# Conditioned feed-forward, gated recurrence and top-one expert layer over a sequence

A Trainium2 kernel in raw Bass, and a series of changes to it. Each change is traced through the code, then its result is given.

The kernel walks 128 time steps in K = 8 blocks of 16, with N = 256 columns per block. In block k, PE runs the recurrence of that block and fits between its products the feed-forward of block k + 1, the expert layer of block k - 1 and the pre-activation of block k + 2. ACT applies Sigmoid, Tanh, Erf and Relu, DVE forms products and the high and low parts of operands, and both read sums from PSUM banks named R, ZH, F, O and L. Counting semaphores such as `cand_mm`, `keep_made` and `res_made` order the engines. `keep_streaming` adds matmuls whose results nobody reads, into bank halves that are free at that step.

## The inputs

The reference program's inputs, by name, type and shape:

~~~text
x: float32 [16, 128, 128]
fside_Bx1x1024x16_0: float32 [16, 1, 128, 16]
cond_1024: float32 [16, 128]
L0_cond_W: float32 [128, 128]
L0_cond_fc_bias: float32 [128]
L0_ffn_W1: float32 [512, 128]
L0_ffn_b1: float32 [512]
L0_ffn_W2: float32 [128, 512]
L0_ffn_b2: float32 [128]
L1_cond_Wxz: float32 [128, 128]
L1_cond_bxz: float32 [128]
L1_cond_Whz: float32 [128, 128]
L1_cond_bhz: float32 [128]
L1_cond_Wxr: float32 [128, 128]
L1_cond_bxr: float32 [128]
L1_cond_Whr: float32 [128, 128]
L1_cond_bhr: float32 [128]
L1_cond_Wxh: float32 [128, 128]
L1_cond_bxh: float32 [128]
L1_cond_Whh: float32 [128, 128]
L1_cond_bhh: float32 [128]
L1_cond_Whq: float32 [128, 128]
L1_cond_bhq: float32 [128]
L1_ffn_router_w: float32 [32, 128]
L1_ffn_router_b: float32 [32]
L1_ffn_weights1: float32 [32, 128, 32]
L1_ffn_bias1: float32 [32, 32]
L1_ffn_weights2: float32 [32, 32, 128]
L1_ffn_bias2: float32 [32, 128]
~~~

## The kernel

This version passes the check below. Parts that the changes do not touch are left out, as marked.

~~~python
import math
from contextlib import ExitStack
import numpy as np
import concourse.bass as bass
from concourse import mybir
F32 = mybir.dt.float32
BF16 = mybir.dt.bfloat16
F16 = mybir.dt.float16
ALU = mybir.AluOpType
ACT = mybir.ActivationFunctionType
AX = mybir.AxisListType
B, T, C = 16, 128, 128
R = 16
FF = 4 * C
NF = FF // C
E, HE = 32, 32
NE = E * HE // 128
STEPS = 16
K = T // STEPS
N = STEPS * B
EPS = 1e-5
HIDDEN_AT = [6 + c for c in range(8)]
LAST_HIDDEN_AT = [4, 5, 6, 7, 9, 10, 11, 12]
FIRST_LATE = 6
LOW_RANK_SCALE = 1.0 / (C * R)
G = B // 2
ROOT_HALF = math.sqrt(0.5)
MASK_BIAS = 128 + 2 * E
OFF = 1e30
NZ = 2
V_COND, V_B1, V_B2, V_BHQ = 0, B, B + NF, 1 + B + NF
V_BLOCK = V_BHQ + 1
V_SELECT = V_BLOCK + B // 2
NV = V_SELECT + B
WARM_UP, WARM_LATER, WARM_LAST = 24, 6, 10
KEEP_PASSES = 3
FIRST_BEFORE = (4, 4, 2, 2, 2, 0, 2, 2, 4, 2, 2, 4, 0, 0, 3, 3)
FIRST_BEHIND = (3, 5, 5, 2, 4, 3, 3, 2, 4, 2, 0, 2, 0, 0, 0, 3)
WHR, WHZ, WHH, WXR, WXZ, WXH, WHQ = range(7)
GATES = 3
def cols(k, n=N):
    return slice(k * n, (k + 1) * n)
def build(nc, xsT, first, second, ffn, gru, gate_bias, consts, expand, router,
          w1, w2, bias1, bias2, outT):
    ctx = ExitStack()
    with ctx:
        def sb(name, shape, dt=F32):
            return ctx.enter_context(nc.sbuf_tensor(name, shape, dt))
        def bank(name):
            return ctx.enter_context(nc.psum_tensor(name, [128, 512], F32))
        def sem(name):
            return ctx.enter_context(nc.semaphore(name))
# ... lines 53 to 136 left out
        def xs(n):
            return x_first if n == 0 else xs_sb[:, cols(n)]
# ... lines 139 to 143 left out
        def low_ps(n, half):
            bank = F_bank[1] if n == 0 and half == 0 else L_bank
            return bank[:, half * 128:half * 128 + 128]
        def pre_ps(n):
            return [O_bank[:, 0:N], R_bank[1][:, 0:N]][n] if n < 2 else R_bank[(n - 1) % 2][:, N:2 * N]
# ... lines 149 to 188 left out
        def hist_col(par, t):
            if t < 0:
                par, t = 1 - par, STEPS - 1
            return hist[:, par, t * B:(t + 1) * B]
        @block.sync
        def _(sp):
# ... lines 195 to 210 left out
            for f in range(K - 1):
                sp.wait_ge(res_made, f + 1)
                sp.dma_start(outT[:, cols(f)], res[:, f % 2, :]).then_inc(out_sent, 16)
                sp.wait_ge(out_sent, 16 * f + 16)
# ... lines 215 to 220 left out
        def _(pool):
            pool.dma_start(const_sb[:], consts).then_inc(const_in, 16)
            nc.gpsimd.memset(ones[:], 1.0).then_inc(ones_set, 1)
            nc.gpsimd.memset(ones16[:], 1.0).then_inc(ones_set, 1)
            nc.gpsimd.memset(expand_off[:], 0.0).then_inc(off_set, 1)
            t_t, t_s = nc.gpsimd.tensor_tensor, nc.gpsimd.tensor_scalar
            pool.wait_ge(off_set, 1)
            pool.wait_ge(second_in, 16)
            t_s(pre_rows[:], pre_bias_sb, 0.0, None, ALU.add).then_inc(pre_rows_made, 1)
            pool.wait_ge(pre_rows_made, 1)
            t_t(pre_rows[32:64, :], pre_bias_sb[32:64, :], pre_rows[32:64, :], ALU.subtract).then_inc(pre_rows_made, 1)
            pool.wait_ge(pre_rows_made, 2)
            pool.wait_ge(gb_in, 16)
            t_s(gbias[:], gb_sb[:], 0.0, None, ALU.add).then_inc(gbias_step, 1)
            pool.wait_ge(gbias_step, 1)
            t_t(gbias[32:64, :], gb_sb[32:64, :], gbias[32:64, :], ALU.subtract).then_inc(gbias_step, 1)
            pool.wait_ge(gbias_step, 2)
            for w in range(2):
                pool.wait_ge(wq_made, 2 * w + 2)
                t_s(wq16[:, w, :], wq[:, w, :], 0.0, None, ALU.add).then_inc(wq16_made, 1)
            pool.wait_ge(wq16_made, 2)
            pool.wait_ge(const_in, 16)
            t_s(ident[:], const_sb[:, 0:128], 0.0, None, ALU.add).then_inc(ident_made, 1)
            pool.wait_ge(router_in, 16)
            t_s(router_hi[:], router_sb[:, 0, :], 0.0, None, ALU.add).then_inc(router_hi_made, 1)
            pool.wait_ge(router_hi_made, 1)
            t_t(router_lo[:], router_sb[:, 0, :], router_hi[:], ALU.subtract).then_inc(router_lo_made, 1)
            t_s(router_rows[:], router_sb[:, 1, :], 0.0, None, ALU.add).then_inc(router_lo_made, 1)
            pool.wait_ge(router_lo_made, 2)
            t_t(router_rows[32:64, :], router_sb[32:64, 1, :], router_rows[32:64, :],
                ALU.subtract).then_inc(router_lo_made, 1)
            pool.wait_ge(router_lo_made, 3)
            pool.wait_ge(b1_in, 16)
            t_s(b1part[:, 0, :], b1_sb[:], 0.0, None, ALU.add).then_inc(b1_step, 1)
            pool.wait_ge(b1_step, 1)
            t_t(b1res[:, 0, :], b1_sb[:], b1part[:, 0, :], ALU.subtract).then_inc(b1_step, 1)
            pool.wait_ge(b1_step, 2)
            t_s(b1part[:, 1, :], b1res[:, 0, :], 0.0, None, ALU.add).then_inc(b1_step, 1)
            pool.wait_ge(b1_step, 3)
            t_t(b1res[:, 1, :], b1res[:, 0, :], b1part[:, 1, :], ALU.subtract).then_inc(b1_step, 1)
            pool.wait_ge(b1_step, 4)
            t_s(b1part[:, 2, :], b1res[:, 1, :], 0.0, None, ALU.add).then_inc(b1_step, 1)
            pool.wait_ge(b1_step, 5)
            pool.wait_ge(b2_in, 16)
            t_s(b2part[:, 0, :], b2_sb[:], 0.0, None, ALU.add).then_inc(b2_step, 1)
            pool.wait_ge(b2_step, 1)
            t_t(b2res[:, 0, :], b2_sb[:], b2part[:, 0, :], ALU.subtract).then_inc(b2_step, 1)
            pool.wait_ge(b2_step, 2)
            t_s(b2part[:, 1, :], b2res[:, 0, :], 0.0, None, ALU.add).then_inc(b2_step, 1)
            pool.wait_ge(b2_step, 3)
            t_t(b2res[:, 1, :], b2res[:, 0, :], b2part[:, 1, :], ALU.subtract).then_inc(b2_step, 1)
            pool.wait_ge(b2_step, 4)
            t_s(b2part[:, 2, :], b2res[:, 1, :], 0.0, None, ALU.add).then_inc(b2_step, 1)
        @block.scalar
        def _(act):
# ... lines 276 to 284 left out
            def first_relu(half, j):
                act.wait_ge(first_hid_mm, NF * half + j + 1)
                at = slice(half * 128, half * 128 + 128)
                nc.scalar.activation(hid_first[:, j, at], F_bank[j % 2][:, at], ACT.Relu,
                                     bias=vec[:, V_B1 + j:V_B1 + j + 1], scale=0.5).then_inc(first_relu_made, 1)
            def ffn_relu_high(n, j):
                act.wait_ge(ffn_hid_mm, (n - 1) * NF + j + 1)
                nc.scalar.activation(hid_hi[:, j, :], F_bank[j % 2][:, 0:N], ACT.Relu,
                                     bias=vec[:, V_B1 + j:V_B1 + j + 1], scale=0.5).then_inc(ffn_hi, 1)
            def y_high(q):
                act.wait_ge(whq_mm, q + 1)
                nc.scalar.activation(y_hi[:], F_bank[1][:, 0:N], ACT.Identity,
                                     bias=vec[:, V_BHQ:V_BHQ + 1]).then_inc(y_hi_made, 1)
            def turned_masks(q):
                act.wait_ge(turn_mm, q + 1)
                nc.scalar.activation(mask[:], maskT_ps[:], ACT.Identity,
                                     bias=const_sb[:, MASK_BIAS:MASK_BIAS + 1]).then_inc(masks_made, 1)
            def expert_high(q, c):
                act.wait_ge(exp_hid_mm, q * NE + c + 1)
                if c >= 4:
                    act.wait_ge(exp_out_mm, q * NE + c - 3)
                nc.scalar.activation(hid_hi[:, c % 4, :], F_bank[c % 2][:, 0:N], ACT.Relu).then_inc(exp_hi, 1)
            def x1_high(n):
                act.wait_ge(x1_made, n + 1)
                nc.scalar.copy(x1_hi[:], x1[:, cols(n)]).then_inc(x1_hi_made, 1)
            def error_function(n):
                act.wait_ge(pre_mm, n + 1)
                nc.scalar.activation(erf[:], pre_ps(n), ACT.Erf, scale=ROOT_HALF).then_inc(erf_made, 1)
            def g_high(n):
                act.wait_ge(g_made, 2 * n + 2)
                nc.scalar.copy(g_hi[:], g[:]).then_inc(g_hi_made, 1)
            def w1_high(c):
                if c == 0:
                    act.wait_ge(w1_in, 16)
                nc.scalar.copy(w1_hi[:, cols(c)], w1_sb[:, cols(c)]).then_inc(w1_hi_made, 1)
            def w2_high(c):
                if c == 0:
                    act.wait_ge(w2_in, 16)
                at = slice(2 * c, 2 * c + 2)
                nc.scalar.copy(w2_hi[:, at, :], w2_sb[:, at, :]).then_inc(w2_hi_made, 1)
            def expander(i):
                if i == 0:
                    act.wait_ge(expand_in, 16)
                    act.wait_ge(off_set, 1)
                nc.scalar.mul(expand_off[0:E, cols(i)], expand_sb[:, cols(i)], OFF).then_inc(expand_made, 1)
            def last_y_high(h):
                act.wait_ge(last_y_mm, h + 1)
                nc.scalar.activation(y_last_hi[:, h, :], L_bank[:, 0:128], ACT.Identity,
                                     bias=vec[:, V_BHQ:V_BHQ + 1]).then_inc(last_y_hi, 1)
            def last_turned(h):
                act.wait_ge(last_turn_mm, h + 1)
                nc.scalar.activation(mask_last[:, h, :], maskT_ps[:, 0:128], ACT.Identity,
                                     bias=const_sb[:, MASK_BIAS:MASK_BIAS + 1]).then_inc(last_masks, 1)
            def last_relu(h, c):
                act.wait_ge(last_hid_mm, h * NE + c + 2)
                nc.scalar.activation(hid_last_hi[:, h, c:c + 2, :],
                                     last_hid_bank[c // 2][:, 0:256].rearrange("p (c n) -> p c n", c=2),
                                     ACT.Relu).then_inc(last_hi, 1)
# ... lines 343 to 353 left out
            for k in range(K):
                par, experts, feed, last = k % 2, k > 0, k < K - 1, k == K - 1
                hidden_at, late = LAST_HIDDEN_AT if last else HIDDEN_AT, FIRST_LATE * (k == 0)
                for t in range(STEPS):
                    p, step = t % 2, k * STEPS + t
                    act.wait_ge(r_mm, step + 1)
                    r_io = R_bank[par][:, t * B:(t + 1) * B]
                    nc.scalar.activation(r_io, r_io, ACT.Sigmoid).then_inc(r_made, 1)
                    act.wait_ge(z_mm, step + 1)
                    z_in = ZH_bank[par][:, t * B:(t + 1) * B]
                    nc.scalar.activation(z_sb[:, p, :], z_in, ACT.Sigmoid).then_inc(z_made, 1)
                    nc.scalar.activation(keep[:, p, :], z_in, ACT.Sigmoid, scale=-1.0).then_inc(keep_made, 1)
                    if experts and t == 0:
                        y_high(k - 1)
                    if k == 0 and t < 2:
                        first_relu(1, 2 * t)
                    if k == 0 and t in (2, 3, 4, 6):
                        w2_high((2, 3, 4, 6).index(t))
                    if k == 0 and t == 5:
                        g_high(1)
                    if feed and 1 <= t - late < 1 + NF:
                        ffn_relu_high(k + 1, t - late - 1)
                    if experts and t == (3 if last else 5):
                        turned_masks(k - 1)
                    if feed and t == (12 if k == 0 else 7):
                        x1_high(k + 1)
                    if k < K - 2 and t == 11:
                        error_function(k + 2)
                    if k < K - 2 and t == 14:
                        g_high(k + 2)
                    if last and t == 8:
                        last_y_high(0)
                    if last and t == 12:
                        last_turned(0)
                    act.wait_ge(cand_mm, step + 1)
                    c_io = ZH_bank[par][:, N + t * B:N + (t + 1) * B]
                    nc.scalar.activation(c_io, c_io, ACT.Tanh).then_inc(cand_made, 1)
                    if feed and 1 <= t - late < 1 + NF:
                        ffn_relu_full(k + 1, t - late - 1)
                    if k == 0 and t < 2:
                        first_relu(1, 2 * t + 1)
                    if k == 0 and t in (2, 4, 5, 6):
                        w1_high((2, 4, 5, 6).index(t))
                    if k == 0 and t == 3:
                        error_function(1)
                    if k == 0 and 11 <= t < 15:
                        expander(t - 11)
                    if experts and t in hidden_at:
                        expert_high(k - 1, hidden_at.index(t))
                    if last and t == 14:
                        last_relu(0, 0)
                    if last and t == 15:
                        last_relu(0, 2)
            last_relu(0, 4)
            last_y_high(1)
            last_relu(0, 6)
            last_turned(1)
            for c in range(0, NE, 2):
                last_relu(1, c)
        @block.vector
        def _(dve):
            def x1_evacuate(n):
                dve.wait_ge(ffn_out_mm, n)
                nc.vector.scalar_tensor_tensor(out=x1[:, cols(n)], in0=O_bank[:, 0:N], scalar=vec[:, V_B2:V_B2 + 1],
                                               in1=xs(n), op0=ALU.add, op1=ALU.add).then_inc(x1_made, 1)
            def x1_first(half):
                dve.wait_ge(first_out_mm, NF * half + NF)
                at = slice(half * 128, half * 128 + 128)
                nc.vector.scalar_tensor_tensor(out=x1[:, at], in0=O_bank[:, at], scalar=vec[:, V_B2:V_B2 + 1],
                                               in1=x_first[:, at], op0=ALU.add,
                                               op1=ALU.add).then_inc(x1_rest_made if half else x1_made, 1)
            def low_rank_masked(n, half):
                dve.wait_ge(low_mm, 2 * n + (1 if n == 0 and half == 0 else 2))
                own = vec[:, V_BLOCK:V_BLOCK + G].rearrange("p (o b) -> p o b", o=1).broadcast_to([128, STEPS, G])
                nc.vector.tensor_tensor(low[:, n % 2, half, :].rearrange("p (t b) -> p t b", b=G),
                                        low_ps(n, half).rearrange("p (t b) -> p t b", b=G), own,
                                        ALU.mult).then_inc(low_made, 1)
            def twice_gelu(n, half=None):
                dve.wait_ge(erf_made, n + 1)
                at = slice(0, N) if half is None else slice(half * 128, half * 128 + 128)
                nc.vector.scalar_tensor_tensor(out=g[:, at], in0=erf[:, at], scalar=1.0, in1=pre_ps(n)[:, at],
                                               op0=ALU.add, op1=ALU.mult).then_inc(g_made, 2 if half is None else 1)
            def x1_low(n, half=None):
                dve.wait_ge(x1_hi_made, n)
                at = slice(0, N) if half is None else slice(half * 128, half * 128 + 128)
                nc.vector.tensor_tensor(x1_lo[:, at], x1[:, cols(n)][:, at], x1_hi[:, at],
                                        ALU.subtract).then_inc(x1_lo_made, 2 if half is None else 1)
            def g_low(n, half=None):
                dve.wait_ge(g_hi_made, n)
                at = slice(0, N) if half is None else slice(half * 128, half * 128 + 128)
                nc.vector.tensor_tensor(g_lo[:, at], g[:, at], g_hi[:, at],
                                        ALU.subtract).then_inc(g_lo_made, 2 if half is None else 1)
            def ffn_low(n, j):
                dve.wait_ge(ffn_relu, (n - 1) * NF + j + 1)
                nc.vector.tensor_tensor(hid_lo[:, j, :], hid[:, j % 2, :], hid_hi[:, j, :],
                                        ALU.subtract).then_inc(ffn_lo, 1)
            def y_low(q):
                dve.wait_ge(y_hi_made, q + 1)
                nc.vector.scalar_tensor_tensor(out=y_lo[:], in0=F_bank[1][:, 0:N], scalar=vec[:, V_BHQ:V_BHQ + 1],
                                               in1=y_hi[:], op0=ALU.add, op1=ALU.subtract).then_inc(y_lo_made, 1)
            experts_down = const_sb[:, 128:128 + E]
            def blocks(row):
                return row.rearrange("p (a b e) -> p a b e", a=2, b=2)[:, :, 0, :]
            def best_logit(q):
                dve.wait_ge(logit_mm, q + 1)
                nc.vector.tensor_reduce(top[:], L_bank[:, N:N + 2 * E].rearrange("p (i e) -> p i e", i=2), AX.X,
                                        ALU.max).then_inc(top_made, 1)
# ... lines 461 to 466 left out
            def first_best(q):
                dve.wait_ge(key_made, 2 * q + 2)
                nc.vector.tensor_reduce(best[:], key[:], AX.X, ALU.max).then_inc(best_made, 1)
# ... lines 470 to 476 left out
            def expert_low(q, c):
                dve.wait_ge(exp_hi, q * NE + c + 1)
                nc.vector.scalar_tensor_tensor(out=hid_lo[:, c % 4, :], in0=F_bank[c % 2][:, 0:N], scalar=0.0,
                                               in1=hid_hi[:, c % 4, :], op0=ALU.max,
                                               op1=ALU.subtract).then_inc(exp_lo, 1)
            def finish(q):
# ... lines 483 to 485 left out
                nc.vector.scalar_tensor_tensor(out=res[:, q % 2, :], in0=O_bank[:, 0:N], scalar=0.0,
                                               in1=x1[:, cols(q)], op0=ALU.max,
                                               op1=ALU.add).then_inc(res_made, 1)
            def last_y_low(h):
                dve.wait_ge(last_y_hi, h + 1)
                nc.vector.scalar_tensor_tensor(out=y_last_lo[:, h, :], in0=L_bank[:, 0:128],
                                               scalar=vec[:, V_BHQ:V_BHQ + 1], in1=y_last_hi[:, h, :],
                                               op0=ALU.add, op1=ALU.subtract).then_inc(last_y_lo, 1)
# ... lines 494 to 525 left out
            for tile in (pen, pen_last):
                nc.vector.memset(tile[:], 0.0).then_inc(zeros_set, 1)
            def below_threshold(w, half):
                at = slice(half * 256, half * 256 + 256)
                nc.vector.tensor_scalar(below[:, w, at], ffn_sb[:, w, at], nthr[:, w:w + 1], None,
                                        ALU.is_lt).then_inc(below_made, 1)
# ... lines 532 to 584 left out
            def w2_low(c):
                dve.wait_ge(w2_hi_made, c // 2 + 1)
                nc.vector.tensor_tensor(w2_lo[:, c, :], w2_sb[:, c, :], w2_hi[:, c, :],
                                        ALU.subtract).then_inc(w2_lo_made, 1)
# ... lines 589 to 602 left out
            for k in range(K):
                par, experts, feed, last = k % 2, k > 0, k < K - 1, k == K - 1
                hidden_at, late = LAST_HIDDEN_AT if last else HIDDEN_AT, FIRST_LATE * (k == 0)
                for t in range(STEPS):
# ... lines 607 to 616 left out
                    nc.vector.tensor_tensor(zh_p[:, q, 0, :], z_sb[:, p, :], h_old, ALU.mult).then_inc(zh_hi, 1)
                    dve.wait_ge(rh_full, step + 1)
                    nc.vector.tensor_tensor(rh_p[:, p, 1, :], rh[:, p, :], rh_p[:, p, 0, :],
                                            ALU.subtract).then_inc(rh_lo, 1)
                    nc.vector.tensor_tensor(zh[:, q, :], z_sb[:, p, :], h_old, ALU.mult).then_inc(zh_full, 1)
                    dve.wait_ge(zh_full, step + 1)
                    nc.vector.tensor_tensor(zh_p[:, q, 1, :], zh[:, q, :], zh_p[:, q, 0, :],
                                            ALU.subtract).then_inc(zh_lo, 1)
# ... lines 625 to 644 left out
                    if last and t == 11:
                        last_best_expert(0)
                    dve.wait_ge(cand_made, step + 1)
                    nc.vector.tensor_tensor(m_p[:, q, 0, :], keep[:, p, :], cand, ALU.mult).then_inc(m_hi, 1)
                    nc.vector.tensor_tensor(m[:, q, :], keep[:, p, :], cand, ALU.mult).then_inc(m_full, 1)
                    dve.wait_ge(m_full, step + 1)
                    nc.vector.tensor_tensor(m_p[:, q, 1, :], m[:, q, :], m_p[:, q, 0, :],
                                            ALU.subtract).then_inc(m_lo, 1)
# ... lines 653 to 689 left out
        def _(pe):
            mm = nc.tensor.matmul
            def three(out, w_hi, w_lo, a_hi, a_lo, stop, start=False):
                mm(out, w_lo, a_hi, start=start, stop=False)
                mm(out, w_hi, a_hi, start=False, stop=False)
                return mm(out, w_hi, a_lo, start=False, stop=stop)
# ... lines 696 to 703 left out
            def ffn_out(n, j):
                w = wq16[:, 1, j * 128:(j + 1) * 128]
                if j == 0 and n >= 3:
                    pe.wait_ge(res_made, n - 2)
                pe.wait_ge(ffn_lo, (n - 1) * NF + j + 1)
                mm(O_bank[:, 0:N], w, hid_hi[:, j, :], start=(j == 0), stop=False)
# ... lines 710 to 712 left out
            def projection(par, gate):
                return [R_bank[par][:, 0:N], ZH_bank[par][:, 0:N], ZH_bank[par][:, N:2 * N]][gate]
            def project_bias(par, gate, start):
                mm(projection(par, gate), gbias[:, gate * C:(gate + 1) * C], ones16[:], start=start, stop=False,
                   skip_group_check=True)
            def project_first(gate, at, n):
                at = slice(at, at + n)
                return mm(projection(0, gate)[:, at], gru_sb[:, WXR + gate, :], x1[:, at], start=False, stop=False,
                          skip_group_check=True)
            def project(n, gate, part):
                w, a = [(gru_lo, x1_hi), (gru_hi, x1_hi), (gru_hi, x1_lo)][part]
                mm(projection(n % 2, gate), w[:, WXR + gate, :], a[:], start=False, stop=False,
                   skip_group_check=True)
            def whq(q, half):
                at = slice(half * (N // 2), (half + 1) * (N // 2))
                i = mm(F_bank[1][:, at], gru_sb[:, WHQ, :], hist[:, q % 2, at], start=True, stop=True)
                if half == 1:
                    i.then_inc(whq_mm, 1)
            def router_logits(q):
# ... lines 732 to 738 left out
                ins.then_inc(logit_mm, 1)
            def turn_masks(q):
                pe.wait_ge(pen_made, 2 * q + 2)
                if q == 0:
                    pe.wait_ge(ident_made, 1)
                for i in range(2):
                    ins = nc.tensor.transpose(maskT_ps[:, i * 128:(i + 1) * 128], pen[:, i, :], ident[:])
                ins.then_inc(turn_mm, 1)
            def expert_hidden(q, c):
                if c >= 2:
                    pe.wait_ge(exp_lo, q * NE + c - 1)
                block_c = slice(c * 128, (c + 1) * 128)
                three(F_bank[c % 2][:, 0:N], w1_hi[:, block_c], w1_lo[:, block_c], y_hi[:], y_lo[:], False, start=True)
# ... lines 752 to 769 left out
            def last_whq(h):
                mm(L_bank[:, 0:128], gru_sb[:, WHQ, :], hist[:, (K - 1) % 2, h * 128:(h + 1) * 128],
                   start=True, stop=True).then_inc(last_y_mm, 1)
            def last_router_logits(h):
                pe.wait_ge(last_y_lo, h + 1)
                out = L_bank[:, N:N + E]
                mm(out, y_last_lo[:, h, :], router_hi[:], start=True, stop=False)
                mm(out, y_last_hi[:, h, :], router_hi[:], start=False, stop=False)
                mm(out, ones16[:, 0:128], router_rows[:], start=False, stop=False)
                mm(out, y_last_hi[:, h, :], router_lo[:], start=False, stop=True).then_inc(last_logit_mm, 1)
            def last_turn_masks(h):
                pe.wait_ge(last_pen, h + 1)
                nc.tensor.transpose(maskT_ps[:, 0:128], pen_last[:, h, :], ident[:]).then_inc(last_turn_mm, 1)
            def last_hid_ps(c):
                return last_hid_bank[c // 2][:, (c % 2) * 128:(c % 2 + 1) * 128]
            def last_hidden(h, c):
                if h == 1 and c % 2 == 0:
                    pe.wait_ge(last_lo, c // 2 + 1)
                block_c = slice(c * 128, (c + 1) * 128)
                out = last_hid_ps(c)
                mm(out, w1_lo[:, block_c], y_last_hi[:, h, :], start=(c % 2 == 0), stop=False, skip_group_check=True)
                mm(out, w1_hi[:, block_c], y_last_hi[:, h, :], start=False, stop=False, skip_group_check=True)
                mm(out, w1_hi[:, block_c], y_last_lo[:, h, :], start=False, stop=False, skip_group_check=True)
            def last_offset(h, c):
                if c == 0:
                    pe.wait_ge(last_masks, h + 1)
                block_c = slice(c * 128, (c + 1) * 128)
                mm(last_hid_ps(c), expand_off[:, block_c], mask_last[:, h, :], start=False,
                   stop=True, skip_group_check=True).then_inc(last_hid_mm, 1)
            def last_out(h, c):
                out = last_out_bank[h][:, 0:128]
                if c == 0:
                    for i in range(3):
                        mm(out, b2part[:, i, :], mask_last[:, h, :], start=(i == 0), stop=False)
                if c % 2 == 0:
                    pe.wait_ge(last_lo, (h * NE + c) // 2 + 1)
                ins = three(out, w2_hi[:, c, :], w2_lo[:, c, :], hid_last_hi[:, h, c, :],
                            hid_last_lo[:, h, c, :], c == NE - 1)
                if c == NE - 1:
                    ins.then_inc(last_out_mm, 1)
            def product(out, gate, part, low=False):
                if not low:
                    mm(out, gru_lo[:, WHR + gate, :], part, start=False, stop=False, skip_group_check=True)
                return mm(out, gru_hi[:, WHR + gate, :], part, start=False, stop=low, skip_group_check=True)
            def by_group(row, half):
                return row.rearrange("p (t g b) -> p t g b", g=2, b=G)[:, :, half, :]
            def low_rank(n, half):
                mm(low_ps(n, half), vi_sb[:, half, :], by_group(xs(n), half),
                   start=True, stop=True).then_inc(low_mm, 1)
            def pre_full(n, at=slice(0, N), start=False):
                mm(pre_ps(n)[:, at], wt_sb[:], xs(n)[:, at], start=start, stop=False, skip_group_check=True)
            def pre_add_bias(n, start=False, done=False):
                every = select[:].rearrange("p (o b) -> p o b", o=1).broadcast_to([128, STEPS, B])
                ins = mm(pre_ps(n).rearrange("p (t b) -> p t b", b=B), pre_rows[:], every, start=start, stop=False,
                         skip_group_check=True)
                if done:
                    ins.then_inc(pre_mm, 1)
# ... lines 827 to 832 left out
            def gamma(w):
                pe.wait_ge((asum_made, sizes_made)[w], 1)
                mm(R_bank[1][:, N + w:N + w + 1], ones[:], asum[:, w:w + 1], start=True, stop=True).then_inc(gamma_mm, 1)
            def warm_up(passes):
                for _ in range(passes):
                    mm(ZH_bank[1][:, 0:128], idle[:], idle[:], start=True, stop=True)
            def passes_before(k, t):
                experts, feed, last = k > 0, k < K - 1, k == K - 1
                if k == 0:
                    return FIRST_BEFORE[t]
                n = 2 * (t == 0) + (t == 1) + (t == (3 if last else 5))
                n += 2 * (feed and 2 <= t < 2 + NF) + 2 * (k < K - 2 and t in (9, 10)) + 2 * (k < K - 3 and t == 11)
                n += 3 * (t in (LAST_HIDDEN_AT if last else HIDDEN_AT)) + 3 * (feed and t >= 14)
                return n + 2 * (last and t == 8) + 2 * (last and 13 <= t < 15) + 3 * (last and t == 15)
            def passes_behind(k, t):
                feed, last = k < K - 1, k == K - 1
                if k == 0:
                    return FIRST_BEHIND[t]
                n = 2 * (feed and 0 <= t < NF) + 3 * (feed and t == 4)
                n += (k < K - 2 and t == 5) + 2 * (k < K - 2 and t in (9, 10)) + 2 * (k < K - 3 and t == 11)
                n += 3 * (t == (4 if last else 6)) + 3 * (t - 1 in (LAST_HIDDEN_AT if last else HIDDEN_AT))
                return n + 3 * (feed and t == 15) + 3 * (last and t >= 14)
            def unread_bank(k, t):
                if k == 0:
                    return L_bank[:, 0:N] if 7 <= t < 11 else F_bank[0][:, 0:N]
                if t == 5 and k < K - 1:
                    return F_bank[0][:, 0:N]
                if t < 4 or k < K - 1 and t >= 14 or k == K - 1 and t == 8:
                    return R_bank[1 - k % 2][:, N:2 * N]
                if k == K - 1 and 12 <= t:
                    return O_bank[:, N:2 * N]
                return None
            def keep_streaming(k, t, passes):
                out = unread_bank(k, t)
                if out is not None:
                    for _ in range(KEEP_PASSES - passes):
                        mm(out, gru_hi[:, WHR, :], gru_hi[:, WHZ:WHZ + 2, :], start=False, stop=False,
                           skip_group_check=True)
            pe.wait_ge(idle_set, 1)
            warm_up(WARM_UP)
            pe.wait_ge(first_in, 16)
            low_rank(0, 0)
            low_rank(0, 1)
# ... lines 876 to 895 left out
            def first_out(half, j):
# ... lines 897 to 899 left out
                mm(O_bank[:, at], wq[:, 1, j * 128:(j + 1) * 128], hid_first[:, j, at],
                   start=(j == 0), stop=(j == NF - 1), skip_group_check=True).then_inc(first_out_mm, 1)
            pe.wait_ge(g_made, 2)
            first_hidden(0, 0)
# ... lines 904 to 925 left out
            for k in range(K):
# ... lines 927 to 931 left out
                for t in range(STEPS):
# ... lines 933 to 936 left out
                    if step > 0:
                        pe.wait_ge(zh_lo, step)
                        product(r_out, 0, zh_p[:, q, 0, :])
                        product(r_out, 0, zh_p[:, q, 1, :], low=True)
                        pe.wait_ge(m_hi, step)
                        product(r_out, 0, m_p[:, q, 0, :])
                        pe.wait_ge(m_full, step)
                        product(z_out, 1, zh_p[:, q, 0, :])
                        product(z_out, 1, zh_p[:, q, 1, :], low=True)
                        product(z_out, 1, m_p[:, q, 0, :])
                        pe.wait_ge(m_lo, step)
                        product(r_out, 0, m_p[:, q, 1, :], low=True).then_inc(r_mm, 1)
                        product(z_out, 1, m_p[:, q, 1, :], low=True).then_inc(z_mm, 1)
                    if k > 0 or t >= 3:
                        keep_streaming(k, t, passes_before(k, t))
                    if experts and t == 0:
                        pe.wait_ge(h_made, step + 1)
                        whq(k - 1, 1)
                    if experts and t == 1:
# ... lines 956 to 997 left out
                            project(k + 1, 0, part)
                    if feed and t == 15:
                        project(k + 1, 1, 2)
                        project(k + 1, 2, 0)
                        project(k + 1, 2, 1)
                    if last and t == 8:
                        pe.wait_ge(h_made, step + 1)
                        last_whq(0)
                    if last and t == 12:
                        last_turn_masks(0)
                    if last and 13 <= t:
                        last_hidden(0, [0, 1, 3][t - 13])
                        last_offset(0, [0, 1, 3][t - 13])
                    pe.wait_ge(rh_hi, step + 1)
                    pe.wait_ge(keep_made, step + 1)
                    c_out = ZH_bank[par][:, N + t * B:N + (t + 1) * B]
                    product(c_out, 2, rh_p[:, q, 0, :])
                    if experts and t in hidden_at:
                        expert_offset(k - 1, hidden_at.index(t))
                    if feed and t in (14, 15):
                        project(k + 1, 1, t - 14)
                    if k == 0 and 3 <= t < 7:
                        if t == 3:
                            pe.wait_ge(x1_rest_made, 1)
                        project_first(1 + (t - 3) // 2, 128 + (t - 3) % 2 * 64, 64)
                    if last and t == 15:
                        pe.wait_ge(res_made, K - 1)
                    if not (experts and t in hidden_at or feed and t in (14, 15) or experts and t == 1 or step < 7
                            or last and t == 14):
                        keep_streaming(k, t, KEEP_PASSES - 1)
                    pe.wait_ge(rh_lo, step + 1)
                    product(c_out, 2, rh_p[:, q, 1, :], low=True).then_inc(cand_mm, 1)
                    if feed and 0 <= t - late < NF:
                        if k == 0 and t == late:
                            pe.wait_ge(wq16_made, 1)
                        ffn_hidden(k + 1, t - late)
                    if feed and t == (5 if k == 0 else 4):
                        if k == 0:
                            pe.wait_ge(g_made, 4)
                        for gate in range(GATES):
                            project_bias(1 - par, gate, gate < 2)
                    if 0 < k < K - 2 and t == 5:
                        if k == 1:
                            pe.wait_ge(xs_in, 16)
                        pre_add_bias(k + 2)
                    if 0 < k < K - 2 and t == 9:
                        pre_full(k + 2, slice(128, 256))
                    if 0 < k < K - 2 and t == 10:
                        pre_low_rank(k + 2, 1)
                    if k < K - 3 and t == 11:
                        low_rank(k + 3, 1)
                    if k == 0 and t == 0:
                        first_hidden(1, 2)
                    if k == 0 and t == 1:
                        first_out(1, 1)
                        pre_add_bias(1, start=True)
                        pre_full(1, slice(0, 128))
                    if k == 0 and t == 2:
# ... lines 1056 to 1066 left out
                    if experts and t == (4 if last else 6):
                        expert_bias2(k - 1)
                    if experts and t - 1 in hidden_at:
                        expert_out(k - 1, hidden_at.index(t - 1))
                    if feed and t == 15:
                        project(k + 1, 2, 2)
                        whq(k, 0)
                    if last and t == 9:
                        last_router_logits(0)
                    keep_streaming(k, t, passes_behind(k, t))
                    if last and t == 14:
                        last_hidden(0, 2)
                        last_offset(0, 2)
                    if last and t == 15:
                        for c in (4, 5):
                            last_hidden(0, c)
                            last_offset(0, c)
            pe.wait_ge(h_made, K * STEPS + 1)
            last_whq(1)
            for c in (6, 7):
                last_hidden(0, c)
                last_offset(0, c)
            last_out(0, 0)
            last_out(0, 1)
            last_router_logits(1)
            for c in range(4):
                last_hidden(1, c)
            last_out(0, 2)
            last_out(0, 3)
            last_turn_masks(1)
            for c in range(4, 6):
                last_out(0, c)
                last_hidden(1, c)
            for c in range(4):
                last_offset(1, c)
            for c in range(6, 8):
                last_out(0, c)
                last_hidden(1, c)
            for c in range(4, 8):
                last_offset(1, c)
            for c in range(NE):
                last_out(1, c)
def kernel(x, fside_Bx1x1024x16_0, cond_1024, L0_cond_W, L0_cond_fc_bias, L0_ffn_W1, L0_ffn_b1,
           L0_ffn_W2, L0_ffn_b2, L1_cond_Wxz, L1_cond_bxz, L1_cond_Whz, L1_cond_bhz, L1_cond_Wxr,
           L1_cond_bxr, L1_cond_Whr, L1_cond_bhr, L1_cond_Wxh, L1_cond_bxh, L1_cond_Whh, L1_cond_bhh,
           L1_cond_Whq, L1_cond_bhq, L1_ffn_router_w, L1_ffn_router_b, L1_ffn_weights1,
           L1_ffn_bias1, L1_ffn_weights2, L1_ffn_bias2):
    import concourse.bacc as bacc
    from concourse.bass_utils import run_bass_kernel_spmd
    a = np.asarray
    f32 = np.float32
    v = a(fside_Bx1x1024x16_0)[:, 0]
    groups = np.arange(128) // R
    twice = np.zeros((128, C), f32)
    pick = np.zeros((128, B), f32)
    gates = np.zeros((128, GATES * C), f32)
    for top in (0, 32):
        twice[top:top + B] = a(cond_1024)
        twice[top + B] = a(L0_cond_fc_bias)
        pick[top:top + B] = np.eye(B, dtype=f32)
        pick[top + B] = 1.0
        gates[top] = np.concatenate([a(L1_cond_bxr), a(L1_cond_bxz), a(L1_cond_bxh)])
        gates[top + 1] = np.concatenate([a(L1_cond_bhr), a(L1_cond_bhz), a(L1_cond_bhh)])
    routes = np.zeros((128, E), f32)
    routes[0] = routes[32] = a(L1_ffn_router_b)
    own = (groups[:, None] == np.arange(G)[None]).astype(f32) * f32(LOW_RANK_SCALE)
    rows = [a(cond_1024), a(L0_ffn_b1).reshape(NF, 128), a(L0_ffn_b2)[None],
            a(L1_cond_bhq)[None]]
    xsT = a(x).transpose(2, 1, 0).reshape(C, T * B)
    arrays = {
        "xsT": xsT,
        "first": np.concatenate([xsT[:, 0:N], v.transpose(1, 0, 2).reshape(C, 2 * 128),
                                 np.concatenate(rows, 0).T, own, pick], 1),
        "second": np.concatenate([v.transpose(0, 2, 1).reshape(2, 128, C), a(L0_cond_W).T[None], twice[None]],
                                 0).transpose(1, 0, 2),
        "ffn": np.stack([a(L0_ffn_W1).T, a(L0_ffn_W2).T.reshape(NF, 128, C).transpose(1, 0, 2).reshape(128, FF)], 1),
        "gru": np.stack([a(w).T for w in (L1_cond_Whr, L1_cond_Whz, L1_cond_Whh, L1_cond_Wxr,
                                          L1_cond_Wxz, L1_cond_Wxh, L1_cond_Whq)], 1),
        "gate_bias": gates,
        "consts": np.concatenate([np.eye(128, dtype=f32), np.tile(np.arange(E, 0, -1, dtype=f32), (128, 2)),
                                  np.repeat(np.asarray([0, 1, 1, 1], f32), 32)[:, None]], 1),
        "expand": np.repeat(np.eye(E, dtype=f32), HE, axis=1),
        "router": np.stack([a(L1_ffn_router_w).T, routes], 1),
        "w1": a(L1_ffn_weights1).transpose(1, 0, 2).reshape(C, E * HE),
        "w2": a(L1_ffn_weights2).reshape(NE, 128, C).transpose(1, 0, 2),
        "bias1": a(L1_ffn_bias1).reshape(NE, 128),
        "bias2": np.concatenate([np.zeros((2 * E, C), f32), a(L1_ffn_bias2), np.zeros((E, C), f32)], 0),
    }
    arrays = {n: np.ascontiguousarray(v) for n, v in arrays.items()}
    nc = bacc.Bacc("TRN2", target_bir_lowering=False, num_devices=1)
    args = [nc.dram_tensor(n, v.shape, mybir.dt.from_np(v.dtype), kind="ExternalInput").ap()
            for n, v in arrays.items()]
    out = nc.dram_tensor("outT", (C, T * B), F32, kind="ExternalOutput").ap()
    build(nc, *args, out)
    r = run_bass_kernel_spmd(nc, [arrays], core_ids=[0])
    return np.ascontiguousarray(a(r.results[0]["outT"]).reshape(C, T, B).transpose(2, 1, 0))
~~~

## The check

Each version is built for the chip and then run in the instruction-level simulator with its race detector on. The run must end, and the outputs must be finite and agree with the reference within bounds. A version can fail by a data race (a PSUM bank conflict among them), a semaphore race, a deadlock, NaN or inf, wrong values, a read of memory that it has not written, or a refusal by the build. The simulator fills memory that was never written with NaN and refuses most reads of bytes that still belong to an earlier tile.

## Change 1, to the kernel above

~~~diff
--- before.py
+++ after.py
@@ -849,18 +849,16 @@
                 if k == 0:
                     return FIRST_BEHIND[t]
                 n = 2 * (feed and 0 <= t < NF) + 3 * (feed and t == 4)
-                n += (k < K - 2 and t == 5) + 2 * (k < K - 2 and t in (9, 10)) + 2 * (k < K - 3 and t == 11)
+                n += (k < K - 2 and t == 5) + (feed and t == 5) + 2 * (k < K - 2 and t in (9, 10)) + 2 * (k < K - 3 and t == 11)
                 n += 3 * (t == (4 if last else 6)) + 3 * (t - 1 in (LAST_HIDDEN_AT if last else HIDDEN_AT))
-                return n + 3 * (feed and t == 15) + 3 * (last and t >= 14)
+                return n + 3 * (feed and t == 15)
             def unread_bank(k, t):
                 if k == 0:
                     return L_bank[:, 0:N] if 7 <= t < 11 else F_bank[0][:, 0:N]
                 if t == 5 and k < K - 1:
                     return F_bank[0][:, 0:N]
-                if t < 4 or k < K - 1 and t >= 14 or k == K - 1 and t == 8:
+                if t < 4 + (k < K - 1) or k < K - 1 and t >= 14 or k == K - 1 and t == 8:
                     return R_bank[1 - k % 2][:, N:2 * N]
-                if k == K - 1 and 12 <= t:
-                    return O_bank[:, N:2 * N]
                 return None
             def keep_streaming(k, t, passes):
                 out = unread_bank(k, t)
~~~

The change extends the `R_bank[1 - k % 2][:, N:2 * N]` target of `keep_streaming` to `t == 4` for middle blocks, drops the `O_bank` target in the last block, and adjusts `passes_behind`. Two things are to be checked: whether every added pass precedes the `start=True` of `project_bias` in that bank, and whether all reads of `pre_ps(k)` by `error_function` and `twice_gelu` have ended by then.

In a middle block `passes_before(k, 4)` is 2, so one pass is issued ahead of the `rh_hi` wait, and `keep_streaming(k, t, KEEP_PASSES - 1)` issues one more. `passes_behind(k, 4)` is 3, so the third call issues none. `project_bias(1 - par, gate, gate < 2)` stands between the second and third calls, and at t == 5 the target is `F_bank[0]`. Matmuls complete in program order, so both passes land before gate 0's `start=True` clears the bits of `R_bank[1 - par]`. `pre_add_bias(k + 2)` then finds columns N:2N clear and overwrites them.

For k >= 2 that range is also `pre_ps(k)`. ACT runs `error_function(k)` and `g_high(k)` in block k - 2, at t 11 and 14. `g_high(k)` waits for `g_made` 2k + 2, which `twice_gelu` raises after its read. PE's first added pass follows its wait for `keep_made` 16k + 4, raised later on ACT, a strict FIFO, so both reads have ended. For k == 1, `pre_ps(1)` lies in `R_bank[1]`, while the passes enter `R_bank[0]`.

Verdict: it passes the check.

Result: the version passed the check.

## Change 2, to the kernel above

~~~diff
--- before.py
+++ after.py
@@ -1040,6 +1040,8 @@
                         if k == 1:
                             pe.wait_ge(xs_in, 16)
                         pre_add_bias(k + 2)
+                    if experts and t == 5 and not last:
+                        turn_masks(k - 1)
                     if 0 < k < K - 2 and t == 9:
                         pre_full(k + 2, slice(128, 256))
                     if 0 < k < K - 2 and t == 10:
@@ -1076,34 +1078,21 @@
                     keep_streaming(k, t, passes_behind(k, t))
                     if last and t == 14:
                         last_hidden(0, 2)
-                        last_offset(0, 2)
                     if last and t == 15:
-                        for c in (4, 5):
-                            last_hidden(0, c)
-                            last_offset(0, c)
+                        last_hidden(0, 4)
+                        last_hidden(0, 5)
             pe.wait_ge(h_made, K * STEPS + 1)
             last_whq(1)
-            for c in (6, 7):
-                last_hidden(0, c)
-                last_offset(0, c)
-            last_out(0, 0)
-            last_out(0, 1)
+            last_hidden(0, 6)
+            last_hidden(0, 7)
             last_router_logits(1)
-            for c in range(4):
+            for c in range(3):
+                last_out(0, c)
+            last_turn_masks(1)
+            for c in range(3, NE):
+                last_out(0, c)
+            for c in range(NE):
                 last_hidden(1, c)
-            last_out(0, 2)
-            last_out(0, 3)
-            last_turn_masks(1)
-            for c in range(4, 6):
-                last_out(0, c)
-                last_hidden(1, c)
-            for c in range(4):
-                last_offset(1, c)
-            for c in range(6, 8):
-                last_out(0, c)
-                last_hidden(1, c)
-            for c in range(4, 8):
-                last_offset(1, c)
             for c in range(NE):
                 last_out(1, c)
 def kernel(x, fside_Bx1x1024x16_0, cond_1024, L0_cond_W, L0_cond_fc_bias, L0_ffn_W1, L0_ffn_b1,
@@ -1143,8 +1132,8 @@
         "gru": np.stack([a(w).T for w in (L1_cond_Whr, L1_cond_Whz, L1_cond_Whh, L1_cond_Wxr,
                                           L1_cond_Wxz, L1_cond_Wxh, L1_cond_Whq)], 1),
         "gate_bias": gates,
-        "consts": np.concatenate([np.eye(128, dtype=f32), np.tile(np.arange(E, 0, -1, dtype=f32), (128, 2)),
-                                  np.repeat(np.asarray([0, 1, 1, 1], f32), 32)[:, None]], 1),
+        "consts": np.concatenate([np.eye(128, dtype=f32), np.tile(np.exp2(np.arange(E, 0, -1)).astype(f32), (128, 2)),
+                                  np.repeat(np.asarray([-1, 1, 0, 1], f32), 32)[:, None]], 1),
         "expand": np.repeat(np.eye(E, dtype=f32), HE, axis=1),
         "router": np.stack([a(L1_ffn_router_w).T, routes], 1),
         "w1": a(L1_ffn_weights1).transpose(1, 0, 2).reshape(C, E * HE),
~~~

The change adds a `turn_masks(k - 1)` call at `t == 5`, removes all but one `last_offset` call, reorders the tail, and replaces the expert keys and mask bias in `consts`. Two things are to be checked: whether `last_hid_mm` reaches the counts for which `last_relu` waits, and whether the new bias column gives `mask` and `mask_last` the values that `expand_off` and `b2part` need.

`last_hid_mm` is incremented in `last_offset`. The diff leaves `last_offset(0, [0, 1, 3][t - 13])` standing, so the count ends at 3, while `last_relu(0, 2)` waits for 4 and would stop ACT in block 7. In `consts`, bias rows 0-31 and 64-95 each fall by one, which acts through `turned_masks`. Block 1 breaks earlier, at that read.

`turned_masks(q)` reads `maskT_ps` once `turn_mm` is q + 1, and the kernel above meets that for q 0 to 6. `passes_before` counts this pass at `t == (3 if last else 5)`, ahead of the `rh_hi` wait. The diff removes no such call, so at k == 1, t == 5 the added one is a second `turn_masks(0)`.

The first call releases ACT. PE then waits for `keep_made` 22, and `turned_masks(0)` is the next ACT instruction after that one. The second call waits for `pen_made` 2 and `ident_made` 1, both already met, and not for `masks_made`. PE may write `maskT_ps` while ACT still reads it, which the Trainium skill ("PSUM — Partial Sum Buffer") lists as a bank collision.

Verdict: it fails with a data race.

Result: the version failed with a data race.

~~~text
PsumBankConflict: PSUM bank conflict (core 0): PE WRITE(L) and the earlier Activation READ(L) both use PSUM bank 7, partitions 0-31, and nothing orders them: the earlier instruction is Activation instruction #138 and engine PE is only synchronized with Activation instructions through #137. Two engines may not access one 2048-byte PSUM bank within the same 32-partition quadrant at the same time, reads included and whether or not their bytes overlap (here partitions 0-127 on Activation and 0-127 on PE): the bank is one single-ported RAM per partition and the hardware does not arbitrate. On trn2 the NEFF runs to completion and NRT reports TRAINIUM_NC_ERROR_TYPE_PSUM_COLLISION (NRT_EXEC_COMPLETED_WITH_ERR, code 1004), a colliding read can return corrupted data and a colliding Activation or DVE write is mostly dropped; measured for every pairing of a PE write, an Activation read or write and a DVE read or write in one block, clean across quadrants and across banks. Order the two with a semaphore wait, or put them on different banks. (neuron-cc's scheduler fences such pairs, in a pass concourse does not run; Tile serializes the accesses to each PSUM bank.)
[cut]
~~~

## Change 3, to the kernel above

~~~diff
--- before.py
+++ after.py
@@ -786,16 +786,14 @@
                 if h == 1 and c % 2 == 0:
                     pe.wait_ge(last_lo, c // 2 + 1)
                 block_c = slice(c * 128, (c + 1) * 128)
-                out = last_hid_ps(c)
-                mm(out, w1_lo[:, block_c], y_last_hi[:, h, :], start=(c % 2 == 0), stop=False, skip_group_check=True)
-                mm(out, w1_hi[:, block_c], y_last_hi[:, h, :], start=False, stop=False, skip_group_check=True)
-                mm(out, w1_hi[:, block_c], y_last_lo[:, h, :], start=False, stop=False, skip_group_check=True)
+                three(last_hid_ps(c), w1_hi[:, block_c], w1_lo[:, block_c], y_last_hi[:, h, :], y_last_lo[:, h, :],
+                      False, start=True)
             def last_offset(h, c):
                 if c == 0:
                     pe.wait_ge(last_masks, h + 1)
                 block_c = slice(c * 128, (c + 1) * 128)
                 mm(last_hid_ps(c), expand_off[:, block_c], mask_last[:, h, :], start=False,
-                   stop=True, skip_group_check=True).then_inc(last_hid_mm, 1)
+                   stop=True).then_inc(last_hid_mm, 1)
             def last_out(h, c):
                 out = last_out_bank[h][:, 0:128]
                 if c == 0:
@@ -843,7 +841,7 @@
                 n = 2 * (t == 0) + (t == 1) + (t == (3 if last else 5))
                 n += 2 * (feed and 2 <= t < 2 + NF) + 2 * (k < K - 2 and t in (9, 10)) + 2 * (k < K - 3 and t == 11)
                 n += 3 * (t in (LAST_HIDDEN_AT if last else HIDDEN_AT)) + 3 * (feed and t >= 14)
-                return n + 2 * (last and t == 8) + 2 * (last and 13 <= t < 15) + 3 * (last and t == 15)
+                return n + 2 * (last and t == 8) + 2 * (last and t >= 13)
             def passes_behind(k, t):
                 feed, last = k < K - 1, k == K - 1
                 if k == 0:
~~~

The change makes `last_hidden` open each `c` with `start=True` through `three`, drops `skip_group_check` there and in `last_offset`, and lowers the last step's count in `passes_before`. Two things are to be checked: whether each `last_offset` finds its partial sum's written-bits still set in `last_hid_bank`, and whether the `O_bank` pass at `t == 15` is ordered against the read by `finish`.

`last_hidden` now opens c and c + 1 with `start=True` in one `last_hid_bank[c // 2]`. By the Trainium skill ("PSUM — Partial Sum Buffer") that clears the written-bits of the whole bank and keeps the data. For h == 0 each `last_offset(0, c)` directly follows its `last_hidden(0, c)`, so its bits are set. For h == 1, `last_hidden(1, 1)` precedes `last_offset(1, 0)`, which overwrites the partial sum; c = 2, 4 and 6 lose theirs the same way. That fault lies in the tail, behind every step of block 7.

At t == 15 of block 7 `passes_before` falls from 3 to 2, so one pass enters `O_bank[:, N:2 * N]`. The sum in `O_bank[:, 0:N]` is complete with `expert_out(6, 7)`, issued at t == 13; `finish(6)` reads it and raises `res_made` to 7. The pass follows waits for `zh_lo`, `m_hi`, `m_full` and `m_lo` at 127. `pe.wait_ge(res_made, K - 1)` stands further down, ahead of the next `keep_streaming`.

In the kernel above every `O_bank` pass of this step stands behind that wait, and no printed line puts `finish(6)` ahead of the other four. PE thus writes while DVE may still read. The columns differ, but bank and quadrants are the same, so the chip collides too.

Verdict: it fails with a data race.

Result: the version failed with a data race.

~~~text
PsumBankConflict: PSUM bank conflict (core 0): PE WRITE(O) and the earlier DVE READ(O) both use PSUM bank 6, partitions 0-31, and nothing orders them: the earlier instruction is DVE instruction #1508 and engine PE is only synchronized with DVE instructions through #1506. Two engines may not access one 2048-byte PSUM bank within the same 32-partition quadrant at the same time, reads included and whether or not their bytes overlap (here partitions 0-127 on DVE and 0-127 on PE): the bank is one single-ported RAM per partition and the hardware does not arbitrate. On trn2 the NEFF runs to completion and NRT reports TRAINIUM_NC_ERROR_TYPE_PSUM_COLLISION (NRT_EXEC_COMPLETED_WITH_ERR, code 1004), a colliding read can return corrupted data and a colliding Activation or DVE write is mostly dropped; measured for every pairing of a PE write, an Activation read or write and a DVE read or write in one block, clean across quadrants and across banks. Order the two with a semaphore wait, or put them on different banks. (neuron-cc's scheduler fences such pairs, in a pass concourse does not run; Tile serializes the accesses to each PSUM bank.)
[cut]
~~~

## Change 4, to the kernel above

~~~diff
--- before.py
+++ after.py
@@ -373,7 +373,7 @@
                         g_high(1)
                     if feed and 1 <= t - late < 1 + NF:
                         ffn_relu_high(k + 1, t - late - 1)
-                    if experts and t == (3 if last else 5):
+                    if last and t == 3:
                         turned_masks(k - 1)
                     if feed and t == (12 if k == 0 else 7):
                         x1_high(k + 1)
@@ -398,6 +398,8 @@
                         error_function(1)
                     if k == 0 and 11 <= t < 15:
                         expander(t - 11)
+                    if experts and t == 5 and not last:
+                        turned_masks(k - 1)
                     if experts and t in hidden_at:
                         expert_high(k - 1, hidden_at.index(t))
                     if last and t == 14:
@@ -780,22 +782,16 @@
             def last_turn_masks(h):
                 pe.wait_ge(last_pen, h + 1)
                 nc.tensor.transpose(maskT_ps[:, 0:128], pen_last[:, h, :], ident[:]).then_inc(last_turn_mm, 1)
-            def last_hid_ps(c):
-                return last_hid_bank[c // 2][:, (c % 2) * 128:(c % 2 + 1) * 128]
             def last_hidden(h, c):
                 if h == 1 and c % 2 == 0:
                     pe.wait_ge(last_lo, c // 2 + 1)
+                out = last_hid_bank[c // 2][:, (c % 2) * 128:(c % 2 + 1) * 128]
                 block_c = slice(c * 128, (c + 1) * 128)
-                out = last_hid_ps(c)
-                mm(out, w1_lo[:, block_c], y_last_hi[:, h, :], start=(c % 2 == 0), stop=False, skip_group_check=True)
-                mm(out, w1_hi[:, block_c], y_last_hi[:, h, :], start=False, stop=False, skip_group_check=True)
-                mm(out, w1_hi[:, block_c], y_last_lo[:, h, :], start=False, stop=False, skip_group_check=True)
-            def last_offset(h, c):
+                three(out, w1_hi[:, block_c], w1_lo[:, block_c], y_last_hi[:, h, :], y_last_lo[:, h, :],
+                      False, start=True)
                 if c == 0:
                     pe.wait_ge(last_masks, h + 1)
-                block_c = slice(c * 128, (c + 1) * 128)
-                mm(last_hid_ps(c), expand_off[:, block_c], mask_last[:, h, :], start=False,
-                   stop=True, skip_group_check=True).then_inc(last_hid_mm, 1)
+                mm(out, expand_off[:, block_c], mask_last[:, h, :], start=False, stop=True).then_inc(last_hid_mm, 1)
             def last_out(h, c):
                 out = last_out_bank[h][:, 0:128]
                 if c == 0:
@@ -843,7 +839,7 @@
                 n = 2 * (t == 0) + (t == 1) + (t == (3 if last else 5))
                 n += 2 * (feed and 2 <= t < 2 + NF) + 2 * (k < K - 2 and t in (9, 10)) + 2 * (k < K - 3 and t == 11)
                 n += 3 * (t in (LAST_HIDDEN_AT if last else HIDDEN_AT)) + 3 * (feed and t >= 14)
-                return n + 2 * (last and t == 8) + 2 * (last and 13 <= t < 15) + 3 * (last and t == 15)
+                return n + 2 * (last and t == 8)
             def passes_behind(k, t):
                 feed, last = k < K - 1, k == K - 1
                 if k == 0:
@@ -851,7 +847,7 @@
                 n = 2 * (feed and 0 <= t < NF) + 3 * (feed and t == 4)
                 n += (k < K - 2 and t == 5) + 2 * (k < K - 2 and t in (9, 10)) + 2 * (k < K - 3 and t == 11)
                 n += 3 * (t == (4 if last else 6)) + 3 * (t - 1 in (LAST_HIDDEN_AT if last else HIDDEN_AT))
-                return n + 3 * (feed and t == 15) + 3 * (last and t >= 14)
+                return n + 3 * (feed and t == 15)
             def unread_bank(k, t):
                 if k == 0:
                     return L_bank[:, 0:N] if 7 <= t < 11 else F_bank[0][:, 0:N]
@@ -859,8 +855,6 @@
                     return F_bank[0][:, 0:N]
                 if t < 4 or k < K - 1 and t >= 14 or k == K - 1 and t == 8:
                     return R_bank[1 - k % 2][:, N:2 * N]
-                if k == K - 1 and 12 <= t:
-                    return O_bank[:, N:2 * N]
                 return None
             def keep_streaming(k, t, passes):
                 out = unread_bank(k, t)
@@ -1007,7 +1001,6 @@
                         last_turn_masks(0)
                     if last and 13 <= t:
                         last_hidden(0, [0, 1, 3][t - 13])
-                        last_offset(0, [0, 1, 3][t - 13])
                     pe.wait_ge(rh_hi, step + 1)
                     pe.wait_ge(keep_made, step + 1)
                     c_out = ZH_bank[par][:, N + t * B:N + (t + 1) * B]
@@ -1020,10 +1013,7 @@
                         if t == 3:
                             pe.wait_ge(x1_rest_made, 1)
                         project_first(1 + (t - 3) // 2, 128 + (t - 3) % 2 * 64, 64)
-                    if last and t == 15:
-                        pe.wait_ge(res_made, K - 1)
-                    if not (experts and t in hidden_at or feed and t in (14, 15) or experts and t == 1 or step < 7
-                            or last and t == 14):
+                    if not (experts and t in hidden_at or feed and t in (14, 15) or experts and t == 1 or step < 7):
                         keep_streaming(k, t, KEEP_PASSES - 1)
                     pe.wait_ge(rh_lo, step + 1)
                     product(c_out, 2, rh_p[:, q, 1, :], low=True).then_inc(cand_mm, 1)
@@ -1076,34 +1066,21 @@
                     keep_streaming(k, t, passes_behind(k, t))
                     if last and t == 14:
                         last_hidden(0, 2)
-                        last_offset(0, 2)
                     if last and t == 15:
-                        for c in (4, 5):
-                            last_hidden(0, c)
-                            last_offset(0, c)
+                        last_hidden(0, 4)
+                        last_hidden(0, 5)
             pe.wait_ge(h_made, K * STEPS + 1)
             last_whq(1)
-            for c in (6, 7):
-                last_hidden(0, c)
-                last_offset(0, c)
-            last_out(0, 0)
-            last_out(0, 1)
+            last_hidden(0, 6)
+            last_hidden(0, 7)
             last_router_logits(1)
-            for c in range(4):
+            for c in range(6):
+                last_out(0, c)
+            last_turn_masks(1)
+            for c in range(6, NE):
+                last_out(0, c)
+            for c in range(NE):
                 last_hidden(1, c)
-            last_out(0, 2)
-            last_out(0, 3)
-            last_turn_masks(1)
-            for c in range(4, 6):
-                last_out(0, c)
-                last_hidden(1, c)
-            for c in range(4):
-                last_offset(1, c)
-            for c in range(6, 8):
-                last_out(0, c)
-                last_hidden(1, c)
-            for c in range(4, 8):
-                last_offset(1, c)
             for c in range(NE):
                 last_out(1, c)
 def kernel(x, fside_Bx1x1024x16_0, cond_1024, L0_cond_W, L0_cond_fc_bias, L0_ffn_W1, L0_ffn_b1,
~~~

The change folds `last_offset` into `last_hidden`, reorders the tail, moves `turned_masks` behind the Tanh in middle blocks, and removes the last block's `O_bank` passes and `res_made` wait. Two things are to be checked: whether each sum in `last_hid_bank` is complete before its bank's next `start=True`, and whether later PE writes still follow the read of `O_bank` by `finish(K - 2)`.

Each `last_hidden(h, c)` issues its three products and the `expand_off` product with `stop=True` back to back, and matmuls complete in program order. The `start=True` of c + 1 clears bits only, so the finished sum of c stays for `last_relu`, which waits for `last_hid_mm` 8h + c + 2. Before h == 1 reopens a bank, `last_out(0, 6)` has waited for `last_lo` 4. `last_y_lo` 2 implies `last_y_high(1)`, behind `last_relu(0, 4)` on ACT. `last_masks` 2, awaited at c == 0, implies `last_relu(0, 6)` before bank 3 reopens.

`unread_bank(7, t)` is None from t == 12, so no pass enters `O_bank`. The kernel above waits on PE for `res_made` 7 ahead of the `cand_mm` 128 product and still ends, so `finish(6)` stands on DVE ahead of its wait for `cand_made` 128. No DVE line changes. `last_out(0, 0)` now follows `last_router_logits(1)`, whose `last_y_lo` 2 comes after `last_whq(1)` and `h_made` 129, hence after step 127's `m`. DVE's queue is strict FIFO, so the read has ended. The moved `turned_masks` still precedes t == 6, the first `expert_offset`.

Verdict: it passes the check.

Result: the version passed the check.

## Change 5, on top of change 4

~~~diff
--- before.py
+++ after.py
@@ -373,7 +373,7 @@
                         g_high(1)
                     if feed and 1 <= t - late < 1 + NF:
                         ffn_relu_high(k + 1, t - late - 1)
-                    if last and t == 3:
+                    if experts and t == (3 if last else 5):
                         turned_masks(k - 1)
                     if feed and t == (12 if k == 0 else 7):
                         x1_high(k + 1)
@@ -398,8 +398,6 @@
                         error_function(1)
                     if k == 0 and 11 <= t < 15:
                         expander(t - 11)
-                    if experts and t == 5 and not last:
-                        turned_masks(k - 1)
                     if experts and t in hidden_at:
                         expert_high(k - 1, hidden_at.index(t))
                     if last and t == 14:
~~~

The change moves the middle blocks' `turned_masks(k - 1)` at `t == 5` from behind the Tanh to ahead of the `cand_mm` wait, under one condition shared with the last block. Two things are to be checked: whether `turn_mm` can reach its count without that step's `cand_made`, and whether `expert_offset` and `expert_bias2` have finished reading the previous `mask` when it is overwritten.

In blocks 1 to 6, ACT at t == 5 now issues the keep activation, then `turned_masks(k - 1)` waiting for `turn_mm` k, then the wait for `cand_mm` 16k + 6. `turn_masks(q)` itself waits for `pen_made` 2q + 2, and `passes_before` counts its pass at t == 5, ahead of the `rh_hi` wait and the `cand_mm` product. The kernel above holds this ACT line at this place. ACT is a strict FIFO, so there too the Tanh stands behind `turn_mm`, and that kernel ends; `pen_made` and `turn_mm` are therefore reached without that step's `cand_made`. Between it and this code no DVE line differs, and PE differs only for `last` or behind the loop. The circle stays open.

The previous `mask` is read in block k - 1: by `expert_bias2` at t == 6 and `expert_offset` at t 6 to 13. ACT reaches `turned_masks(k - 1)` behind `act.wait_ge(z_mm, step + 1)`, count 16k + 6, raised by a product of block k. Matmuls complete in program order, so all those reads have ended before the overwrite. For k == 1 there is no previous `mask`.

Verdict: it passes the check.

Result: the version passed the check.
